# Moving the attention output projection into the spare half of the transpose bank and issuing it one step earlier

A Trainium2 kernel in raw Bass, reviewed for correctness before it was run.

## The reference

~~~python
import numpy as np
import jax
import jax.numpy as jnp
def _softmax(x, axis=-1):
    return jax.nn.softmax(x, axis=axis)
def _gelu(x):
    return jax.nn.gelu(x, approximate=True)
def _silu(x):
    return jax.nn.silu(x)
def _sigmoid(x):
    return jax.nn.sigmoid(x)
def _layernorm(x, axis=-1, eps=1e-05):
    m = jnp.mean(x, axis=axis, keepdims=True)
    v = jnp.var(x, axis=axis, keepdims=True)
    return (x - m) / jnp.sqrt(v + eps)
def _scatter_add(tgt, idx, src, axis=0):
    return tgt.at[idx].add(src)
def _segment_sum(src, seg, n):
    return jax.ops.segment_sum(src, seg, n)
kernel_name = 'mk_seq_postln_d1_jaxref_r4_f0de2a'
def setup_inputs(seed: int=0):
    np.random.seed(seed)
    _w = jnp.asarray
    def _L0_attn_setup():
        import jax, jax.numpy as jnp
        import numpy as np
        B, T, C = (4, 512, 256)
        H = 16
        D = C // H
        EPS = 1e-05
        def _rwkv_scan(r, k, v, w):
            b, t, c = r.shape
            wh = w.reshape(H, D)
            def split(u):
                return u.reshape(b, t, H, D).transpose(1, 0, 2, 3)
            rT, kT, vT = (split(r), split(k), split(v))
            def step(state, inp):
                kt, vt, rt = inp
                state = state * wh[None, :, :, None] + kt[..., :, None] * vt[..., None, :]
                out = jnp.einsum('bhij,bhj->bhi', state, rt)
                return (state, out)
            state0 = jnp.zeros((b, H, D, D), r.dtype)
            _, outs = jax.lax.scan(step, state0, (kT, vT, rT))
            return outs.transpose(1, 0, 2, 3).reshape(b, t, c)
        key = jax.random.key(seed)
        ks = jax.random.split(key, 14)
        std = 1.0 / np.sqrt(C)
        inp = {'x': jax.random.normal(ks[0], (B, T, C), jnp.float32), 'time_decay': jax.random.uniform(ks[1], (C,), jnp.float32, -0.1, -0.01), 'time_mix_k': jax.random.uniform(ks[2], (C,), jnp.float32, -0.1, 0.1), 'time_mix_v': jax.random.uniform(ks[3], (C,), jnp.float32, -0.1, 0.1), 'time_mix_r': jax.random.uniform(ks[4], (C,), jnp.float32, -0.1, 0.1), 'time_mix_g': jax.random.uniform(ks[5], (C,), jnp.float32, -0.1, 0.1), 'W_r': jax.random.normal(ks[6], (C, C), jnp.float32) * std, 'W_k': jax.random.normal(ks[7], (C, C), jnp.float32) * std, 'W_v': jax.random.normal(ks[8], (C, C), jnp.float32) * std, 'W_g': jax.random.normal(ks[9], (C, C), jnp.float32) * std, 'W_o': jax.random.normal(ks[10], (C, C), jnp.float32) * std, 'ln_gamma': jnp.ones((C,), jnp.float32), 'ln_beta': jnp.zeros((C,), jnp.float32)}
        return inp
    _L0_attn_in = _L0_attn_setup()
    def _L0_ffn_setup():
        import jax, jax.numpy as jnp
        import numpy as np
        BLOCK = 16
        _GRID = jnp.array([0.0, 0.5, 1.0, 1.5, 2.0, 3.0, 4.0, 6.0], dtype=jnp.float32)
        _MID = jnp.array([0.25, 0.75, 1.25, 1.75, 2.5, 3.5, 5.0], dtype=jnp.float32)
        def fp4_quant_dequant(x):
            shape = x.shape
            xb = x.reshape(shape[:-1] + (shape[-1] // BLOCK, BLOCK))
            scale = jnp.max(jnp.abs(xb), axis=-1, keepdims=True) / 6.0
            scale = jnp.maximum(scale, jnp.float32(1e-12))
            xn = xb / scale
            idx = jnp.searchsorted(_MID, jnp.abs(xn))
            q = _GRID[idx] * jnp.sign(xn) * scale
            return q.reshape(shape)
        def fp4_linear(x, w):
            xq = fp4_quant_dequant(x)
            wq = fp4_quant_dequant(w)
            return jnp.einsum('bsk,nk->bsn', xq, wq)
        key = jax.random.key(seed)
        k1, k2, k3, k4 = jax.random.split(key, 4)
        H, I = (256, 704)
        x = jax.random.normal(k1, (4, 1024, H), dtype=jnp.float32)
        w_gate = jax.random.normal(k2, (I, H), dtype=jnp.float32) * 0.02
        w_up = jax.random.normal(k3, (I, H), dtype=jnp.float32) * 0.02
        w_down = jax.random.normal(k4, (H, I), dtype=jnp.float32) * 0.02
        return {'x': x, 'w_gate': w_gate, 'w_up': w_up, 'w_down': w_down}
    _L0_ffn_in = _L0_ffn_setup()
    _d = {'L0_attn_x': _L0_attn_in['x'], 'L0_attn_time_decay': _L0_attn_in['time_decay'], 'L0_attn_time_mix_k': _L0_attn_in['time_mix_k'], 'L0_attn_time_mix_v': _L0_attn_in['time_mix_v'], 'L0_attn_time_mix_r': _L0_attn_in['time_mix_r'], 'L0_attn_time_mix_g': _L0_attn_in['time_mix_g'], 'L0_attn_W_r': _L0_attn_in['W_r'], 'L0_attn_W_k': _L0_attn_in['W_k'], 'L0_attn_W_v': _L0_attn_in['W_v'], 'L0_attn_W_g': _L0_attn_in['W_g'], 'L0_attn_W_o': _L0_attn_in['W_o'], 'L0_attn_ln_gamma': _L0_attn_in['ln_gamma'], 'L0_attn_ln_beta': _L0_attn_in['ln_beta'], 'L0_ffn_w_gate': _L0_ffn_in['w_gate'], 'L0_ffn_w_up': _L0_ffn_in['w_up'], 'L0_ffn_w_down': _L0_ffn_in['w_down']}
    _x0 = _d['L0_attn_x']
    _d['L0_attn_x'] = jax.random.normal(jax.random.fold_in(jax.random.key(seed), 1), (4, 1024, 256), dtype=_x0.dtype)
    del _x0
    return _d
def reference(L0_attn_x, L0_attn_time_decay, L0_attn_time_mix_k, L0_attn_time_mix_v, L0_attn_time_mix_r, L0_attn_time_mix_g, L0_attn_W_r, L0_attn_W_k, L0_attn_W_v, L0_attn_W_g, L0_attn_W_o, L0_attn_ln_gamma, L0_attn_ln_beta, L0_ffn_w_gate, L0_ffn_w_up, L0_ffn_w_down):
    def _L0_attn_ref(x, time_decay, time_mix_k, time_mix_v, time_mix_r, time_mix_g, W_r, W_k, W_v, W_g, W_o, ln_gamma, ln_beta):
        import jax, jax.numpy as jnp
        import numpy as np
        B, T, C = (4, 512, 256)
        H = 16
        D = C // H
        EPS = 1e-05
        def _rwkv_scan(r, k, v, w):
            b, t, c = r.shape
            wh = w.reshape(H, D)
            def split(u):
                return u.reshape(b, t, H, D).transpose(1, 0, 2, 3)
            rT, kT, vT = (split(r), split(k), split(v))
            def step(state, inp):
                kt, vt, rt = inp
                state = state * wh[None, :, :, None] + kt[..., :, None] * vt[..., None, :]
                out = jnp.einsum('bhij,bhj->bhi', state, rt)
                return (state, out)
            state0 = jnp.zeros((b, H, D, D), r.dtype)
            _, outs = jax.lax.scan(step, state0, (kT, vT, rT))
            return outs.transpose(1, 0, 2, 3).reshape(b, t, c)
        xx = jnp.concatenate([x[:, 1:2, :], x[:, :-1, :]], axis=1) - x
        xk = x + xx * time_mix_k
        xv = x + xx * time_mix_v
        xr = x + xx * time_mix_r
        xg = x + xx * time_mix_g
        r = xr @ W_r.T
        k = xk @ W_k.T
        v = xv @ W_v.T
        g = jax.nn.sigmoid(xg @ W_g.T)
        w = jnp.exp(-jnp.exp(time_decay))
        attn = _rwkv_scan(r, k, v, w)
        y = attn * g @ W_o.T
        mu = jnp.mean(y, axis=-1, keepdims=True)
        var = jnp.mean(jnp.square(y - mu), axis=-1, keepdims=True)
        return (y - mu) / jnp.sqrt(var + EPS) * ln_gamma + ln_beta
    def _L0_ffn_ref(x, w_gate, w_up, w_down):
        import jax, jax.numpy as jnp
        import numpy as np
        BLOCK = 16
        _GRID = jnp.array([0.0, 0.5, 1.0, 1.5, 2.0, 3.0, 4.0, 6.0], dtype=jnp.float32)
        _MID = jnp.array([0.25, 0.75, 1.25, 1.75, 2.5, 3.5, 5.0], dtype=jnp.float32)
        def fp4_quant_dequant(x):
            shape = x.shape
            xb = x.reshape(shape[:-1] + (shape[-1] // BLOCK, BLOCK))
            scale = jnp.max(jnp.abs(xb), axis=-1, keepdims=True) / 6.0
            scale = jnp.maximum(scale, jnp.float32(1e-12))
            xn = xb / scale
            idx = jnp.searchsorted(_MID, jnp.abs(xn))
            q = _GRID[idx] * jnp.sign(xn) * scale
            return q.reshape(shape)
        def fp4_linear(x, w):
            xq = fp4_quant_dequant(x)
            wq = fp4_quant_dequant(w)
            return jnp.einsum('bsk,nk->bsn', xq, wq)
        gate = fp4_linear(x, w_gate)
        y = fp4_linear(x, w_up)
        h = jax.nn.silu(gate) * y
        return fp4_linear(h, w_down)
    x = L0_attn_x
    x = _layernorm(x + _L0_attn_ref(x, L0_attn_time_decay, L0_attn_time_mix_k, L0_attn_time_mix_v, L0_attn_time_mix_r, L0_attn_time_mix_g, L0_attn_W_r, L0_attn_W_k, L0_attn_W_v, L0_attn_W_g, L0_attn_W_o, L0_attn_ln_gamma, L0_attn_ln_beta), axis=-1)
    x = _layernorm(x + _L0_ffn_ref(x, L0_ffn_w_gate, L0_ffn_w_up, L0_ffn_w_down), axis=-1)
    return x
_drawn_inputs = setup_inputs
def setup_inputs(seed=0):
    import zlib
    import numpy as np
    out = dict(_drawn_inputs(seed))
    spreads = {'L0_attn_ln_gamma': (1.0, 0.2), 'L0_attn_ln_beta': (0.0, 0.1)}
    factors = {'L0_attn_time_decay': 5.845}
    for name, (base, spread) in spreads.items():
        noise = np.random.default_rng([zlib.crc32(name.encode()), seed]).standard_normal(out[name].shape)
        drawn = base * np.exp(spread * noise) if base else spread * noise
        out[name] = jnp.asarray(drawn.astype(out[name].dtype))
    for name, factor in factors.items():
        out[name] = (out[name] * factor).astype(out[name].dtype)
    return out
~~~

## The kernel before

This version passed the check below.

Parts that the change does not touch are left out, as marked.

~~~python
from contextlib import ExitStack
import concourse.bass as bass
from concourse import mybir
F32 = mybir.dt.float32
F32R = mybir.dt.float32r
I32 = mybir.dt.int32
ALU = mybir.AluOpType
ACT = mybir.ActivationFunctionType
AX = mybir.AxisListType
P = 128
B, T, C = 4, 1024, 256
HEADS, D = 16, 16
HID = 704
BLK = 16
KC = C // P
TPB = T // P
MID = P // 2 - 1
NH = (HID + P - 1) // P
HPAD = NH * P
HH = HID // 2
QUADS = HEADS // 4
EPS = 1e-5
TWO_UP = 0x40800000
ROUND_UP = 0x0B400000
ROUND = 1.5 * 2.0 ** 22
BELOW = 1.0 - 2.0 ** -23
R, V, G, K = range(4)
XR = 8
SAFE_DECAY = 1.0
SCAN = 6
FFN = 1
LAG_MAX = 7 + FFN
TAB, LN, LN2, QN = 11, 8, 4, 7
class Tile:
    def __init__(self, b, c, back=0):
# ... lines 36 to 79 left out
def build(nc, x, time_decay, mix_k, mix_v, mix_r, mix_g, w_r, w_k, w_v, w_g, w_o, gamma, beta,
          w_gate, w_up, w_down, out):
    with ExitStack() as ctx:
        def sb(name, shape, dt=F32):
            return ctx.enter_context(nc.sbuf_tensor(name, shape, dt))[:]
        def sem(name):
            return ctx.enter_context(nc.semaphore(name))
        bank = [ctx.enter_context(nc.psum_tensor(f"bank{i}", [P, 512], F32))[:] for i in range(8)]
        B_T, B_PA, B_PB, B_S0, B_S1, B_O, B_GATE, B_UP = bank
        w_bank = (B_GATE, B_UP)
        s_bank = (B_PA, B_PB, B_S0, B_S1)
        ident = sb("ident", [P, P])
# ... lines 92 to 112 left out
        half_decay = sb("half_decay", [P, KC, 2 * D])
        gamma_b = sb("gamma_b", [P, C])
        beta_b = sb("beta_b", [P, C])
        proj_t = sb("proj_t", [P, 5, KC, C])
        late = sb("late", [P, 4 * HID + HH])
        gu_in = late[:, 0:2 * NH * C].rearrange("p (i j c) -> p i j c", i=2, j=NH)
# ... lines 119 to 147 left out
        state = sb("state", [P, 2, KC, 2 * D])
        attn = sb("attn", [P, 2, KC, P])
        u1 = sb("u1", [P, C])
        u = sb("u", [P, C])
        x1 = sb("x1", [P, TPB, C])
# ... lines 153 to 157 left out
        stats = sb("stats", [P, 3, 6])
        mv = sb("mv", [P, 3, 2])
        veps = sb("veps", [P, 3])
        rstd = sb("rstd", [P, 3])
# ... lines 162 to 190 left out
        x_tr, r_v_done, g_k_done, v_tr, s_done = (sem("x_tr"), sem("r_v_done"), sem("g_k_done"),
                                                 sem("v_tr"), sem("s_done"))
        o_done, u_done, wo_done, xq_tr, gu_done = (sem("o_done"), sem("u_done"), sem("wo_done"),
                                                  sem("xq_tr"), sem("gu_done"))
        h_tr, down_done = sem("h_tr"), sem("down_done")
# ... lines 196 to 200 left out
        x_mean, y_mean = sem("x_mean"), sem("y_mean")
        s_moved, sig_ready, xq_t_ready, h_t_ready = (sem("s_moved"), sem("sig_ready"),
                                                    sem("xq_t_ready"), sem("h_t_ready"))
        s_masked, gate_pow_ready, rstd_ready, rstd2_ready = (
            sem("s_masked"), sem("gate_pow_ready"), sem("rstd_ready"), sem("rstd2_ready"))
        xb_ready, state_ready, xq_ready, hq_ready = (sem("xb_ready"), sem("state_ready"),
                                                    sem("xq_ready"), sem("hq_ready"))
        shifted, mixed, kd_ready, attn_ready, s_added, s_half_ready = (
            sem("shifted"), sem("mixed"), sem("kd_ready"), sem("attn_ready"), sem("s_added"),
            sem("s_half_ready"))
        ln_step, xquant_step, hid_step, hquant_step, ln2_step = (
            sem("ln_step"), sem("xquant_step"), sem("hid_step"), sem("hquant_step"), sem("ln2_step"))
        y_ready, xq_copied = sem("y_ready"), sem("xq_copied")
        gu_hi_ready, gu_lo_ready = sem("gu_hi_ready"), sem("gu_lo_ready")
# ... lines 215 to 237 left out
        def _(sp):
# ... lines 239 to 242 left out
            sp.dma_start(td, time_decay.rearrange("(k p) -> p k", p=P),
                         allow_slow_non_contiguous=True).then_inc(small_in, 16)
            sp.dma_start(gamma_b, gamma.partition_broadcast(P)).then_inc(small_in, 16)
            sp.dma_start(beta_b, beta.partition_broadcast(P)).then_inc(small_in, 16)
            for c in range(2):
# ... lines 248 to 271 left out
        def _(pool):
# ... lines 273 to 290 left out
            def rstd_of(t, i, general):
                wait(pool, ln_step if i < 2 else ln2_step, t.count(LN if i < 2 else LN2,
                                                                  (3, 8, 4)[i]))
                if i:
# ... lines 295 to 297 left out
                if i:
                    ready = x_norm_ready if i == 1 else rstd2_ready
                    wait(pool, (rstd_ready, x_rstd, y_rstd)[i], t.count(1, 1))
                    if general:
                        g.tensor_tensor(nmr[:, i:i + 1], mv[:, i, 0:1], rstd[:, i:i + 1], ALU.mult
                                        ).then_inc((rstd_ready, x_mean, y_mean)[i], 1)
                        wait(pool, (rstd_ready, x_mean, y_mean)[i], t.count(1, 1))
                        g.tensor_tensor(nmr[:, i:i + 1], nmr[:, i:i + 1], minus, ALU.mult
                                        ).then_inc(ready, 1)
                    else:
                        g.tensor_scalar(nmr[:, i:i + 1], mv[:, i, 0:1], rstd[:, i:i + 1], -1.0,
                                        ALU.mult, ALU.mult).then_inc(ready, 1)
            def mask(t, q):
# ... lines 311 to 322 left out
            def step(tile, general):
# ... lines 324 to 343 left out
                if t is not None:
                    wait(pool, x_in[t.c], t.affine(16, 16))
                    wait(pool, ln_step, t.count(LN, 5 - 2 * LN))
                    g.tensor_tensor(xb[:, t.c % 2], x_tok[:, t.c], beta_b, ALU.add
                                    ).then_inc(xb_ready, 1)
# ... lines 349 to 396 left out
        def _(act):
# ... lines 398 to 404 left out
            def move_x(t):
                wait(act, x_tr, t.count(1, 1))
                wait(act, mixed, t.count(4, -4))
                s.copy(x_t[:, t.c % 2, :, 1:P + 1],
                       B_T[:, 0:C].rearrange("p (k n) -> p k n", k=KC)).then_inc(x_moved, 1)
                wait(act, x_moved, t.count(1, 1))
                prev = x_t[:, t.c % 2, :, 2:3] if t.c == 0 else x_t[:, (t.c + 1) % 2, :, P:P + 1]
# ... lines 412 to 421 left out
            for i in range(5):
                act.wait_ge(w_tr, i + 1)
                s.copy(proj_t[:, i].rearrange("p k c -> p (k c)"), w_bank[i % 2]).then_inc(w_moved, 1)
            def move_gate_up(m):
                n = 5 + 4 * m
# ... lines 427 to 451 left out
            def gate(t, i):
                wait(act, gu_done, t.count(2, i + 1))
                wait(act, hid_step, t.count(2, i - 1))
                s.activation(sig_h[:, i], B_GATE[:, 0:HH], ACT.Silu).then_inc(sig_ready, 1)
            def normalised(dst, src, i, sem):
                s.activation(dst, src, ACT.Identity, bias=nmr[:, i:i + 1], scale=rstd[:, i:i + 1]
                             ).then_inc(sem, 1)
            def step(tile, general):
                o_used, u_used = (attn_ready, attn_ready) if general else (o_done, u_done)
                ffn, x_slots = (0, 4) if general else (FFN, TPB)
                t = tile(0)
# ... lines 463 to 465 left out
                if t is not None:
                    wait(act, xq_tr, t.count(1, 1))
                    wait(act, gu_done, t.count(2, -2))
                    s.copy(xq_hi[:, t.c % 2], B_T[:, 0:C].rearrange("p (k n) -> p k n", k=KC)
                           ).then_inc(xq_copied, 1)
                t = tile(1)
# ... lines 472 to 509 left out
                if t is not None:
                    wait(act, v_tr, t.count(1, 1))
                    wait(act, u_used, t.count(1, -3))
                    s.copy(v_tok[:, t.c % 4], B_T[:, 0:C]).then_inc(v_tok_ready, 1)
                t = tile(4)
                if t is not None:
                    wait(act, x_norm_ready, t.count(1, 1))
                    wait(act, ln_step, t.count(LN, LN))
                    wait(act, ln2_step, t.count(LN2, 1 - x_slots * LN2))
                    wait(act, xquant_step, t.count(QN, 4 - x_slots * QN))
# ... lines 520 to 528 left out
        def _(pe):
            t_ = nc.tensor
            def transpose_x(t, general):
                wait(pe, x_in[t.c], t.affine(16, 16))
# ... lines 533 to 535 left out
                for k in range(KC):
                    mm = t_.transpose(B_T[:, k * P:(k + 1) * P],
                                      x_tok[:, t.c, k * P:(k + 1) * P], ident)
                mm.then_inc(x_tr, 1)
            pe.wait_ge(const_step, 6)
            transpose_x(Tile(0, 0), False)
            pe.wait_ge(exceeds_ready, 1)
            t_.matmul(B_PB[0:1, 0:KC], ones[:, 0:1], exceeds, start=True, stop=True
                      ).then_inc(exceeds_sum, 1)
            pe.wait_ge(tab_step, 8)
            for k in range(KC):
                mm = t_.transpose(B_O[:, k * P:(k + 1) * P], ipow_t[:, k], ident)
            mm.then_inc(ipow_tr, 1)
            pe.wait_ge(tab_step, TAB)
            for k in range(KC):
                mm = t_.matmul(B_S0[:, k * P:(k + 1) * P], block, diag[:, k],
                               start=True, stop=True)
            mm.then_inc(block_mm, 1)
# ... lines 554 to 556 left out
            for n in range(5):
                room(n)
                for k in range(KC):
                    for m in range(KC):
                        mm = t_.transpose(w_bank[n % 2][:, k * C + m * P:k * C + (m + 1) * P],
                                          w_in[:, n, m, k * P:(k + 1) * P], ident)
                mm.then_inc(w_tr, 1)
            def turn_gate_up(m):
                pe.wait_ge(q_ready, 3 * (m + 1))
                n = 5 + 4 * m
                for k in range(KC):
                    for lo, hi in ((0, 4), (4, NH)):
                        room(n)
                        for j in range(lo, hi):
                            rows = min(P, HID - j * P)
                            mm = t_.transpose(w_bank[n % 2][:, (j - lo) * P:(j - lo) * P + rows],
                                              gu_in[0:rows, m, j, k * P:(k + 1) * P],
                                              ident[0:rows, 0:rows])
                        mm.then_inc(w_tr, 1)
                        n += 1
            def turn_down():
                pe.wait_ge(q_ready, len(pieces))
                for j in range(NH):
                    n = 13 + j
                    room(n)
                    rows = min(P, HID - j * P)
                    for m in range(KC):
                        mm = t_.transpose(w_bank[n % 2][0:rows, m * P:(m + 1) * P],
                                          down_in[:, m, j * P:j * P + rows], ident)
                    mm.then_inc(w_tr, 1)
            def early(c, general):
                for stage, turn in enumerate((lambda: turn_gate_up(0), lambda: turn_gate_up(1),
                                              turn_down)):
                    if c == turn_at(stage, general):
                        if c >= 4:
                            pe.wait_ge(ln_step, LN * (c - 4) + 4)
                        turn()
                        pe.wait_ge(w_moved, (9, 13, 13 + NH)[stage])
                        if stage == 2:
                            pe.wait_ge(gu_lo_ready, 4)
            pe.wait_ge(w_moved, 5)
            pe.wait_ge(tabs_moved, 5)
            def scores_of(t):
                wait(pe, rv_ready, t.count(1, 2))
                wait(pe, r_par_ready, t.count(2, 4))
                wait(pe, tanh_ready, t.count(1, 2))
                wait(pe, kd_ready, t.count(1, 2))
                wait(pe, ln2_step, t.count(LN2, 1 - (5 + FFN) * LN2))
                wait(pe, h_t_ready, t.count(2, -8 - 2 * FFN))
                wait(pe, s_moved, t.count(QUADS, 0))
                for hf in range(KC):
                    for q in range(QUADS):
                        rows = slice(32 * q, 32 * q + 32)
                        mm = t_.matmul(s_bank[q][:, hf * 256:hf * 256 + 256],
                                       rv[rows, t.c % 4, 1, hf],
                                       r_par[rows, t.c % 2, hf].rearrange("p r n -> p (r n)"),
                                       start=True, stop=True, skip_group_check=True)
                        if hf == KC - 1:
                            mm.then_inc(s_done, 1)
            def sums_of(t):
                wait(pe, kd_ready, t.count(1, 1))
                wait(pe, v_tok_ready, t.count(1, 1))
                wait(pe, attn_ready, t.count(1, 0))
                wait(pe, s_added, t.affine(TPB - 1, t.c))
                for hf in range(KC):
                    for p in range(4):
                        rows = slice(32 * p, 32 * p + 32)
                        mm = t_.matmul(B_O[rows, 256 + 32 * hf:256 + 32 * hf + 32],
                                       v_tok[:, t.c % 4, hf * P + 32 * p:hf * P + 32 * p + 32],
                                       kd_pair(t.c % 4, 4 * hf + p),
                                       start=True, stop=True, skip_group_check=True)
                mm.then_inc(u_done, 1)
                if t.c:
                    wait(pe, state_ready, t.affine(TPB - 1, t.c))
                    for hf in range(KC):
                        for p in range(4):
                            rows = slice(32 * p, 32 * p + 32)
                            t_.matmul(B_O[rows, hf * P:(hf + 1) * P], state[rows, t.c % 2, hf],
                                      rv[rows, t.c % 4, 0, hf], start=(hf == 0), stop=False,
                                      skip_group_check=True)
            def outs_of(t):
                wait(pe, s_masked, t.count(QUADS, QUADS))
                for i in range(4):
                    hf, par = i // 2, i % 2
                    for q in range(QUADS):
                        row = 32 * q
                        h = 8 * hf + 2 * q + par
                        mm = t_.matmul(B_O[row:row + 32, hf * P:(hf + 1) * P],
                                       kd[:, t.c % 4, 32 * h:32 * h + 32], scores[:, t.c % 2, 4 * q + i],
                                       start=(t.c == 0 and i == 0), stop=(par == 1),
                                       skip_group_check=True)
                mm.then_inc(o_done, 1)
            def gate_up(t, i, ffn):
                if i == 0:
                    wait(pe, xq_t_ready, t.count(1, 1))
                    wait(pe, ln_step, t.count(LN, LN * (1 + ffn) + 4))
                wait(pe, sig_ready, t.count(2, i))
                wait(pe, hid_step, t.count(2, i))
                for b, o in ((B_GATE, 0), (B_UP, HID)):
                    parts = [(x, w, k) for x, w in ((xq_hi, gu_hi), (xq_hi, gu_lo), (xq_lo, gu_hi))
                             for k in range(KC)]
                    for n, (x, w, k) in enumerate(parts):
                        mm = t_.matmul(b[:, 0:HH], x[:, t.c % 2, k], w[:, k, o + i * HH:o + (i + 1) * HH],
                                       start=(n == 0), stop=(n == len(parts) - 1))
                mm.then_inc(gu_done, 1)
            def project_g(t):
                for m in range(KC):
                    for k in range(KC):
                        t_.matmul(B_PB[:, m * P:(m + 1) * P], proj_t[:, G, k, m * P:(m + 1) * P],
                                  mix[:, t.c % 2, G, k], start=(k == 0), stop=(k == KC - 1))
            def project_r_v(t, general):
                ffn = 0 if general else FFN
                wait(pe, mixed, t.count(4, 4))
                if not general:
                    wait(pe, h_t_ready, t.count(2, -10 - 2 * ffn))
                    wait(pe, s_moved, t.count(QUADS, 2 - 2 * QUADS))
                    wait(pe, tanh_ready, t.count(1, 0))
                    wait(pe, kd_ready, t.count(1, 0))
                    project_g(t)
                wait(pe, ln2_step, t.count(LN2, 1 - (6 + ffn) * LN2))
                wait(pe, h_t_ready, t.count(2, -10 - 2 * ffn))
                wait(pe, rv_ready, t.count(1, 0))
                if not general:
                    wait(pe, r_par_ready, t.count(2, 0))
                    wait(pe, s_moved, t.count(QUADS, 2 - 2 * QUADS))
                wait(pe, tanh_ready, t.count(1, 0))
                wait(pe, kd_ready, t.count(1, 0))
                for i in (R, V):
                    for m in range(KC):
                        for k in range(KC):
                            o = (i * KC + m) * P
                            mm = t_.matmul(B_PA[:, o:o + P], proj_t[:, i, k, m * P:(m + 1) * P],
                                           mix[:, t.c % 2, i, k], start=(k == 0), stop=(k == KC - 1))
                mm.then_inc(r_v_done, 1)
            def project_g_k(t, general):
                if general:
                    project_g(t)
                    for m in range(KC):
                        for k in range(KC):
                            mm = t_.matmul(B_PB[:, C + m * P:C + (m + 1) * P],
                                           proj_t[:, K, k, m * P:(m + 1) * P],
                                           mix[:, t.c % 2, K, k], start=(k == 0), stop=(k == KC - 1))
                else:
                    for k in range(KC):
                        mm = t_.matmul(B_PB[:, C:2 * C], mix[:, t.c % 2, K, k], proj_t[:, K, k],
                                       start=(k == 0), stop=(k == KC - 1))
                mm.then_inc(g_k_done, 1)
            def spread_heads(t):
                for hf in range(KC):
                    with pe.Fori(0, D) as j:
                        wait(pe, rv_ready, t.count(1, 1))
                        pe.wait_ge(scan_step, t.count(SCAN * KC * D, SCAN * D * hf) + SCAN * j + 2)
                        for b, i in ((B_S0, 1), (B_S1, 0)):
                            mm = t_.matmul(b[:, 0:P], select, rv[:, t.c % 4, i, hf], start=True, stop=True)
                        mm.then_inc(spread, 1)
            def step(tile, general):
                ffn = 0 if general else FFN
                t = tile(4)
                if t is not None and general:
                    spread_heads(t)
                t = tile(0)
                if t is not None and not t.first():
                    transpose_x(t, general)
                t = tile(4)
                if t is not None:
                    wait(pe, attn_ready, t.count(1, 1))
                    wait(pe, sig_ready, t.count(2, -2 - 2 * ffn))
                    wait(pe, ln_step, t.count(LN, 4 - LN))
                    for k in range(KC):
                        mm = t_.matmul(B_GATE[:, 0:C], attn[:, t.c % 2, k], proj_t[:, 4, k],
                                       start=(k == 0), stop=(k == KC - 1))
                    mm.then_inc(wo_done, 1)
                t = tile(5 + ffn)
                if t is not None:
                    wait(pe, xq_ready, t.count(1, 1))
                    wait(pe, v_tok_ready, t.count(1, 4 + ffn))
                    wait(pe, xq_t_ready, t.count(1, 0))
                    wait(pe, x_moved, t.count(1, 6 + ffn))
                    for k in range(KC):
                        mm = t_.transpose(B_T[:, k * P:(k + 1) * P],
                                          xq[:, t.c, k * P:(k + 1) * P], ident)
                    mm.then_inc(xq_tr, 1)
                t = tile(1)
                if t is not None:
                    project_r_v(t, general)
                    project_g_k(t, general)
                t = None if general else tile(3)
                if t is not None:
                    sums_of(t)
                    outs_of(t)
                t = None if general else tile(2)
                if t is not None:
                    scores_of(t)
                t = tile(5 + ffn)
                if t is not None:
                    gate_up(t, 0, ffn)
                t = tile(6 + ffn)
                if t is not None:
                    wait(pe, hq_ready, t.count(1, 1))
                    wait(pe, rv_ready, t.count(1, 6 + ffn))
                    if not general:
                        wait(pe, r_par_ready, t.count(2, 12 + 2 * ffn))
                        wait(pe, s_moved, t.count(QUADS, (4 + ffn) * QUADS + 2))
                    wait(pe, tanh_ready, t.count(1, 6 + ffn))
                    wait(pe, kd_ready, t.count(1, 6 + ffn))
                    wait(pe, ln2_step, t.count(LN2, 1 - LN2))
                    for j in range(NH):
                        b = B_PA if j < 4 else B_PB
                        mm = t_.transpose(b[:, (j % 4) * P:(j % 4 + 1) * P],
                                          hq[:, t.c % 2, j * P:(j + 1) * P], ident)
                    mm.then_inc(h_tr, 1)
                t = tile(1)
                if t is not None:
                    wait(pe, rv_ready, t.count(1, 1))
                    wait(pe, x_moved, t.count(1, 2))
                    wait(pe, xq_t_ready, t.count(1, -3 - ffn))
                    wait(pe, v_tok_ready, t.count(1, 0))
                    for k in range(KC):
                        mm = t_.transpose(B_T[:, k * P:(k + 1) * P], rv[:, t.c % 4, 1, k], ident)
                    mm.then_inc(v_tr, 1)
                t = tile(5 + ffn)
                if t is not None:
                    gate_up(t, 1, ffn)
                t = tile(6 + ffn)
                if t is not None:
                    for j in range(NH):
                        if j in (0, 4):
                            wait(pe, h_t_ready, t.count(2, 1 + j // 4))
                        mm = t_.matmul(B_PA[:, 0:C], hq_t[:, t.c % 2, j], down_t[:, j],
                                       start=(j == 0), stop=(j == NH - 1))
                    mm.then_inc(down_done, 1)
            pe.wait_ge(flag_ready, 2)
            either_path(pe, flag, lambda general: run_tiles(
                pe, lambda tile: step(tile, general), general,
                early=lambda c: early(c, general)))
        @blk.vector
        def _(dve):
            v = nc.vector
            def settle_dve(n):
                v.memset(idle[0:1, 4 + n:5 + n], 0.0)
            def chained(ins, sem, value):
                ins.then_inc(sem, 1)
                wait(dve, sem, value)
            def grid(k, src, dst, nb, scale, inv, mag, sem, at):
                rows = src.shape[0]
                s3, d3, m = blocks(src, nb), blocks(dst, nb), mag[0:rows, 0:nb * BLK]
                sc, iv = scale[0:rows, 0:nb], inv[0:rows, 0:nb]
                if k:
                    wait(dve, sem, at(k))
                if k == 0:
                    ins = v.tensor_reduce(sc, s3, AX.X, ALU.max, apply_absolute_value=True)
                elif k == 1:
                    ins = v.tensor_scalar(sc, sc, 1.0 / 6.0, 1e-12, ALU.mult, ALU.max)
                elif k == 2:
# ... lines 811 to 874 left out
            def early(c, general):
# ... lines 876 to 882 left out
                if c == 0 and general:
                    for n in range(0, len(pieces), 2):
                        weights(n)
                    for m in range(2):
                        low_parts(m)
            def norm(k, src, n, sem, t, first):
                if k:
                    wait(dve, sem, t.count(LN if n < 2 else LN2, first + k - 1))
                if k == 0:
                    v.bn_stats(stats[:, n], src).then_inc(sem, 1)
                elif k == 1:
                    settle_dve(n)
                    v.bn_aggr(mv[:, n], stats[:, n]).then_inc(sem, 1)
                else:
                    v.tensor_scalar(veps[:, n:n + 1], mv[:, n, 1:2], EPS, None, ALU.add
                                    ).then_inc(sem, 1)
            def scan_heads(t):
# ... lines 900 to 902 left out
                for hf in range(KC):
                    done = t.count(SCAN * KC * D, SCAN * D * hf)
                    wait(dve, attn_ready, t.count(1, 0))
                    v.memset(scan_sum[:, hf], 0.0).then_inc(scan_reset, 1)
                    with dve.Fori(0, D) as j:
# ... lines 908 to 929 left out
            def step(tile, general):
                ffn = 0 if general else FFN
                t0, t1, t3, t4 = (tile(lag) for lag in (0, 1, 3, 4))
                t5, t6, t7 = (tile(lag + ffn) for lag in (5, 6, 7))
                tx = t4 if general else tile(5)
                def mix_of(i):
                    if t0 is None:
                        return
                    if i == 0:
                        wait(dve, shifted, t0.count(1, 1))
                        wait(dve, r_v_done, t0.count(1, -1))
                        wait(dve, g_k_done, t0.count(1, -1))
                    for k in range(KC):
                        ins = v.scalar_tensor_tensor(
                            mix[:, t0.c % 2, i, k], shift[:, t0.c % 2, k], mu[:, i, k:k + 1],
                            x_t[:, t0.c % 2, k, 1:P + 1], ALU.mult, ALU.add)
                    ins.then_inc(mixed, 1)
                def xgrid(k):
                    if tx is None:
                        return
                    if k == 0:
                        wait(dve, x1_ready, tx.count(1, 1))
                        wait(dve, xq_ready, tx.count(1, 0))
                    grid(k, x1[:, tx.c], x_grid, C // BLK, x_scale, x_inv, x_mag, xquant_step,
                         lambda i: tx.count(QN, i))
                def hgrid(k):
                    if t6 is None:
                        return
                    if k == 0:
                        wait(dve, hid_step, t6.count(2, 2))
                        wait(dve, hq_ready, t6.count(1, 0))
                    grid(k, hid, h_grid, HID // BLK, h_scale, h_inv, h_mag, hquant_step,
                         lambda i: t6.count(QN, i))
                def norm1(k):
                    if t4 is not None:
                        if k == 0:
                            wait(dve, wo_done, t4.count(1, 1))
                        norm(k, B_GATE[:, 0:C], 0, ln_step, t4, 1)
                def norm2(k):
                    if t4 is not None:
                        if k == 0:
                            wait(dve, ln_step, t4.count(LN, 5))
                        norm(k, u, 1, ln_step, t4, 6)
                def norm3(k):
                    if t7 is not None:
                        if k == 0:
                            wait(dve, ln2_step, t7.count(LN2, 1))
                        norm(k, u2, 2, ln2_step, t7, 2)
                def gated(i):
                    if t5 is None:
                        return
                    if i == 0:
                        wait(dve, hquant_step, t5.count(QN, 0))
                    wait(dve, sig_ready, t5.count(2, i + 1))
                    v.tensor_tensor(hid[:, i * HH:(i + 1) * HH], sig_h[:, i], B_UP[:, 0:HH], ALU.mult
                                    ).then_inc(hid_step, 1)
                if t4 is not None and general:
                    scan_heads(t4)
                    dve.wait_ge(scan_step, t4.count(SCAN * KC * D, SCAN * KC * D) + 1)
                    wait(dve, gate_pow_ready, t4.count(1, 1))
                    wait(dve, wo_done, t4.count(1, -1))
                    v.tensor_tensor(attn[:, t4.c % 2], scan_sum, gate_pow[:, t4.c % 4], ALU.mult
                                    ).then_inc(attn_ready, 1)
                def xstep(k):
                    if not general:
                        xgrid(k)
                def gate_power():
                    if t1 is None:
                        return
                    wait(dve, attn_ready, t1.count(1, -3))
                    wait(dve, tanh_ready, t1.count(1, 1))
                    if general:
                        wait(dve, pow_reset, 1)
                    v.scalar_tensor_tensor(gate_pow[:, t1.c % 4], sig_g[:, t1.c % 2], 1.0, half_pow,
                                           ALU.add, ALU.mult).then_inc(gate_pow_ready, 1)
                hgrid(0)
                hgrid(1)
                if t7 is not None:
                    wait(dve, down_done, t7.count(1, 1))
                    wait(dve, y_ready, t7.count(1, 0))
                    v.tensor_tensor(u2, B_PA[:, 0:C], x1[:, t7.c], ALU.add).then_inc(ln2_step, 1)
                hgrid(2)
                norm3(0)
                norm1(0)
                hgrid(3)
                xstep(0)
                norm1(1)
                norm3(1)
                norm1(2)
                norm3(2)
                if t5 is not None:
                    wait(dve, xq_copied, t5.count(1, 1))
                    wait(dve, gu_done, t5.count(2, -2))
                    v.tensor_tensor(xq_lo[:, t5.c % 2],
                                    B_T[:, 0:C].rearrange("p (k n) -> p k n", k=KC),
                                    xq_hi[:, t5.c % 2].bitcast(F32), ALU.subtract
                                    ).then_inc(xq_t_ready, 1)
                if t4 is not None:
                    v.scalar_tensor_tensor(u1, B_GATE[:, 0:C], mv[:, 0, 0:1], gamma_b,
                                           ALU.subtract, ALU.mult).then_inc(ln_step, 1)
                hgrid(4)
                xstep(1)
                if t4 is not None:
                    wait(dve, ln_step, t4.count(LN, 4))
                    wait(dve, rstd_ready, t4.count(1, 1))
                    wait(dve, xb_ready, t4.count(1, 1))
                    wait(dve, x1_ready, t4.count(1, 0))
                    v.scalar_tensor_tensor(u, u1, rstd[:, 0:1], xb[:, t4.c % 2], ALU.mult, ALU.add
                                           ).then_inc(ln_step, 1)
                if t1 is not None:
                    wait(dve, g_k_done, t1.count(1, 1))
                    wait(dve, tanh_ready, t1.count(1, 1))
                    wait(dve, attn_ready if general else u_done, t1.count(1, -3))
                    if general:
                        v.tensor_copy(kd[:, t1.c % 4, 0:C], B_PB[:, C:2 * C]).then_inc(kd_ready, 1)
                    else:
                        v.tensor_tensor(heads(kd[:, t1.c % 4]),
                                        B_PB[:, C:2 * C].rearrange("p (a b i) -> p a b i", b=2, i=D),
                                        ipow.rearrange("p (a b i) -> p a b i", b=2, i=D), ALU.mult
                                        ).then_inc(kd_ready, 1)
                    if general:
                        gate_power()
                if general:
                    hgrid(5)
                    norm2(0)
                    hgrid(6)
                else:
                    hgrid(5)
                    hgrid(6)
                    norm2(0)
# ... lines 1060 to 1062 left out
                if t3 is not None and not general:
                    wait(dve, o_done, t3.count(1, 1))
                    wait(dve, u_done, t3.count(1, 1))
                    wait(dve, gate_pow_ready, t3.count(1, 1))
                    wait(dve, wo_done, t3.count(1, -1))
                    v.tensor_tensor(attn[:, t3.c % 2], B_O[:, 0:256].rearrange("p (k n) -> p k n", k=KC),
                                    gate_pow[:, t3.c % 4], ALU.mult).then_inc(attn_ready, 1)
                norm2(2)
                if moves:
# ... lines 1072 to 1114 left out
_INS = ["L0_attn_x", "L0_attn_time_decay", "L0_attn_time_mix_k", "L0_attn_time_mix_v",
# ... lines 1116 to 1118 left out
_OUTS = [((B, T, C), "float32")]
def kernel(**inputs):
# ... lines 1121 to 1126 left out
    for name in _INS:
        a = _np.ascontiguousarray(inputs[name])
        arrays[f"in_{name}_dram"] = a
        args.append(nc.dram_tensor(f"in_{name}_dram", a.shape, _mybir.dt.from_np(a.dtype), kind="ExternalInput").ap())
    for i, (shape, dtype) in enumerate(_OUTS):
        dt = _mybir.dt.from_np(_np.dtype(dtype))
        args.append(nc.dram_tensor(f"out_{i}_dram", shape, dt, kind="ExternalOutput").ap())
# ... lines 1134 to 1138 left out
~~~

## The change

The output projection `W_o` used to borrow the gate bank `B_GATE`, so it had to wait for the SiLU of an earlier tile, and `gate_up` and the weight turning had to wait for the first layer norm. The change puts its result in the unused columns `B_T[:, C:2 * C]` of the transpose bank and drops those cross waits. On the fast path the projection is issued as `project_out(tile(3))` at the end of the step that produces `attn`, so the next step's layer norm finds its input ready. The general path keeps it at `tile(4)` near the start of the step.

~~~diff
--- before.py
+++ after.py
@@ -587,10 +587,8 @@
             def early(c, general):
                 for stage, turn in enumerate((lambda: turn_gate_up(0), lambda: turn_gate_up(1),
                                               turn_down)):
                     if c == turn_at(stage, general):
-                        if c >= 4:
-                            pe.wait_ge(ln_step, LN * (c - 4) + 4)
                         turn()
                         pe.wait_ge(w_moved, (9, 13, 13 + NH)[stage])
                         if stage == 2:
                             pe.wait_ge(gu_lo_ready, 4)
@@ -645,12 +643,11 @@
                                        kd[:, t.c % 4, 32 * h:32 * h + 32], scores[:, t.c % 2, 4 * q + i],
                                        start=(t.c == 0 and i == 0), stop=(par == 1),
                                        skip_group_check=True)
                 mm.then_inc(o_done, 1)
-            def gate_up(t, i, ffn):
+            def gate_up(t, i):
                 if i == 0:
                     wait(pe, xq_t_ready, t.count(1, 1))
-                    wait(pe, ln_step, t.count(LN, LN * (1 + ffn) + 4))
                 wait(pe, sig_ready, t.count(2, i))
                 wait(pe, hid_step, t.count(2, i))
                 for b, o in ((B_GATE, 0), (B_UP, HID)):
                     parts = [(x, w, k) for x, w in ((xq_hi, gu_hi), (xq_hi, gu_lo), (xq_lo, gu_hi))
@@ -700,8 +697,16 @@
                     for k in range(KC):
                         mm = t_.matmul(B_PB[:, C:2 * C], mix[:, t.c % 2, K, k], proj_t[:, K, k],
                                        start=(k == 0), stop=(k == KC - 1))
                 mm.then_inc(g_k_done, 1)
+            def project_out(t):
+                if t is not None:
+                    wait(pe, attn_ready, t.count(1, 1))
+                    wait(pe, ln_step, t.count(LN, 4 - LN))
+                    for k in range(KC):
+                        mm = t_.matmul(B_T[:, C:2 * C], attn[:, t.c % 2, k], proj_t[:, 4, k],
+                                       start=(k == 0), stop=(k == KC - 1))
+                    mm.then_inc(wo_done, 1)
             def spread_heads(t):
                 for hf in range(KC):
                     with pe.Fori(0, D) as j:
                         wait(pe, rv_ready, t.count(1, 1))
@@ -716,17 +721,10 @@
                     spread_heads(t)
                 t = tile(0)
                 if t is not None and not t.first():
                     transpose_x(t, general)
-                t = tile(4)
-                if t is not None:
-                    wait(pe, attn_ready, t.count(1, 1))
-                    wait(pe, sig_ready, t.count(2, -2 - 2 * ffn))
-                    wait(pe, ln_step, t.count(LN, 4 - LN))
-                    for k in range(KC):
-                        mm = t_.matmul(B_GATE[:, 0:C], attn[:, t.c % 2, k], proj_t[:, 4, k],
-                                       start=(k == 0), stop=(k == KC - 1))
-                    mm.then_inc(wo_done, 1)
+                if general:
+                    project_out(tile(4))
                 t = tile(5 + ffn)
                 if t is not None:
                     wait(pe, xq_ready, t.count(1, 1))
                     wait(pe, v_tok_ready, t.count(1, 4 + ffn))
@@ -748,9 +746,9 @@
                 if t is not None:
                     scores_of(t)
                 t = tile(5 + ffn)
                 if t is not None:
-                    gate_up(t, 0, ffn)
+                    gate_up(t, 0)
                 t = tile(6 + ffn)
                 if t is not None:
                     wait(pe, hq_ready, t.count(1, 1))
                     wait(pe, rv_ready, t.count(1, 6 + ffn))
@@ -773,11 +771,13 @@
                     wait(pe, v_tok_ready, t.count(1, 0))
                     for k in range(KC):
                         mm = t_.transpose(B_T[:, k * P:(k + 1) * P], rv[:, t.c % 4, 1, k], ident)
                     mm.then_inc(v_tr, 1)
+                if not general:
+                    project_out(tile(3))
                 t = tile(5 + ffn)
                 if t is not None:
-                    gate_up(t, 1, ffn)
+                    gate_up(t, 1)
                 t = tile(6 + ffn)
                 if t is not None:
                     for j in range(NH):
                         if j in (0, 4):
@@ -963,9 +963,9 @@
                 def norm1(k):
                     if t4 is not None:
                         if k == 0:
                             wait(dve, wo_done, t4.count(1, 1))
-                        norm(k, B_GATE[:, 0:C], 0, ln_step, t4, 1)
+                        norm(k, B_T[:, C:2 * C], 0, ln_step, t4, 1)
                 def norm2(k):
                     if t4 is not None:
                         if k == 0:
                             wait(dve, ln_step, t4.count(LN, 5))
@@ -1024,9 +1024,9 @@
                                     B_T[:, 0:C].rearrange("p (k n) -> p k n", k=KC),
                                     xq_hi[:, t5.c % 2].bitcast(F32), ALU.subtract
                                     ).then_inc(xq_t_ready, 1)
                 if t4 is not None:
-                    v.scalar_tensor_tensor(u1, B_GATE[:, 0:C], mv[:, 0, 0:1], gamma_b,
+                    v.scalar_tensor_tensor(u1, B_T[:, C:2 * C], mv[:, 0, 0:1], gamma_b,
                                            ALU.subtract, ALU.mult).then_inc(ln_step, 1)
                 hgrid(4)
                 xstep(1)
                 if t4 is not None:
~~~

## The check

The check is the build for the chip, then a run in the instruction-level simulator with its race detector on. The run must end, and the outputs must be finite and agree with the reference within bounds. The ways it can end:

A. it passes
B. a data race: two accesses to the same memory (SBUF, PSUM or DRAM) that nothing orders, a PSUM bank conflict among them
C. a semaphore race: a wait that different increments can meet, or an increment or clear that is not ordered with a wait and can change what the wait sees
D. deadlock or hang: instructions wait on each other for ever, whether the build finds the cycle, the simulator stops, or the run times out
E. NaN or inf turns up in an output or on the way
F. wrong values: finite, but they differ from the reference by more than the check allows
G. a read of memory that was never written or still holds another tile's data, or an access out of bounds
H. the build refuses the kernel: no space, an operand or instruction that the hardware rules do not allow, or a check of the builder such as low-precision accumulation
I. the chip stops the program with an error

## The review, before the run

**Data in `B_T[:, C:2 * C]`.** PE writes it in `project_out`. DVE reads it in `norm1(0)` and again in `u1`. The read follows `wait(dve, wo_done, t4.count(1, 1))`. The next write waits on `wait(pe, ln_step, t.count(LN, 4 - LN))`, which is the previous tile's `u1`. The bytes themselves are safe.

**`attn` slots.** There are two. DVE waits `wo_done, t3.count(1, -1)` before rewriting one, which is the projection two tiles back. Safe.

**Removed waits.** `gate_up` and `early` waited on `ln_step` only because the projection lived in `B_GATE`, which is also `w_bank[0]`. With the projection gone, `sig_ready` and `hid_step` still guard `B_GATE` and `B_UP`. Safe.

**Deadlock.** On the fast path PE now needs `attn_ready` for tile 3 before `gate_up(t, 1)`. The visible DVE work before `attn` in that step waits, among others, on `g_k_done`, `o_done`, `xq_copied` and the previous step's `wo_done`. PE's part of all of these comes before the new wait. The `ln_step` value is reached by `u1`, which also precedes `attn`. A cycle would need `gated(1)` ahead of `attn` in the omitted lines, which is unlikely.

**Accumulation bits.** Each output starts at `k == 0` and finishes at `k == KC - 1` with no other matmul in the bank between. Later transposes may clear bits but not data. Safe.

**Bank sharing in `B_T`: least trust.** Columns 0:256 and 256:512 of fp32 are one 2 KiB bank over all 128 partitions. The Trainium skill's PSUM page says two engines in the same bank and quadrant collide even at disjoint columns, reads against reads included. The bank must therefore be serialised as a whole.

The old code did this. The `xq` transpose waits on `v_tok_ready`, `xq_t_ready` and `x_moved`. The `v` transpose waits on `x_moved`, `xq_t_ready` and `v_tok_ready`. Elsewhere, the DVE `kd` read of `B_PB[:, C:2 * C]` waits on `tanh_ready`, apparently only to stay clear of the ACT read of the other half.

On the fast path, PE issues the `v` transpose with `mm.then_inc(v_tr, 1)` and then goes straight to `project_out(tile(3))`. ACT answers `v_tr` with `s.copy(v_tok[:, t.c % 4], B_T[:, 0:C])`. `project_out` waits only on `attn_ready` and `ln_step`, and neither follows this copy. `attn` for tile 3 needs `o_done`, `u_done`, `gate_pow_ready` and an older `wo_done`. All of these can be met before the `v` transpose of tile 1 is even issued. PE can write columns 256:512 while ACT reads columns 0:256. A wait on `v_tok_ready` for tile 1 is missing.

The reverse direction is open as well. In the next step, `transpose_x(tile(0))` and the `xq` transpose write `B_T[:, 0:C]`. Meanwhile DVE runs `bn_stats` on `B_T[:, C:2 * C]`. The visible transpose waits contain no `ln_step`, and the three omitted lines of `transpose_x` are unchanged, from a time when none was needed. The ACT `xq_hi` copy is likewise unordered against that `bn_stats`.

In the general path, `project_out(tile(4))` follows `transpose_x` directly while ACT's `move_x` reads `B_T[:, 0:C]`. That is the same fault.

A race detector that tracks banks should report the first of these once the pipeline holds enough tiles. The values would otherwise be right, since no bytes overlap.

**Numerics and shapes.** `B_T[:, C:2 * C]` is [128, 256], matching `u1` and `gamma_b`. The arithmetic is unchanged.

Chances: A 10%, B 82%, C 1%, D 3%, E 0.5%, F 1%, G 1%, H 1%, I 0.5%.

Forecast: B

## The result

The version failed with a data race.

~~~text
PsumBankConflict: PSUM bank conflict (core 0): Activation READ(bank0) and the earlier PE WRITE(bank0) both use PSUM bank 0, partitions 0-31, and nothing orders them: the earlier instruction is PE instruction #135 and engine Activation is only synchronized with PE instructions through #133. Two engines may not access one 2048-byte PSUM bank within the same 32-partition quadrant at the same time, reads included and whether or not their bytes overlap (here partitions 0-127 on PE and 0-127 on Activation): the bank is one single-ported RAM per partition and the hardware does not arbitrate. On trn2 the NEFF runs to completion and NRT reports TRAINIUM_NC_ERROR_TYPE_PSUM_COLLISION (NRT_EXEC_COMPLETED_WITH_ERR, code 1004), a colliding read can return corrupted data and a colliding Activation or DVE write is mostly dropped; measured for every pairing of a PE write, an Activation read or write and a DVE read or write in one block, clean across quadrants and across banks. Order the two with a semaphore wait, or put them on different banks. (neuron-cc's scheduler fences such pairs, in a pass concourse does not run; Tile serializes the accesses to each PSUM bank.)
Prior Instruction I-4446 :  PE Matmult out=[dt.float32@bank0_set+256:[[512, 128], [1, 256]]] in=[dt.float32@proj_t_set+2304:[[2560, 128], [1, 256]], dt.float32@attn_set+128:[[512, 128], [1, 128]]] start_tensor_calc=False stop_tensor_calc=True tile_size=(128, 128) tile_position=(0, 0)  update:S[wo_done]++1
Current Instruction I-1988 : ACT TensorCopy wait:S[v_tr]>=3 out=[dt.float32@v_tok_set+512:[[1024, 128], [1, 256]]] in=[dt.float32@bank0_set:[[512, 128], [1, 256]]]  update:S[v_tok_ready]++1
~~~

## The repair

A later version passed the same check. Against the failing version:

~~~diff
--- before.py
+++ after.py
@@ -593,18 +593,19 @@
                         if stage == 2:
                             pe.wait_ge(gu_lo_ready, 4)
             pe.wait_ge(w_moved, 5)
             pe.wait_ge(tabs_moved, 5)
             def scores_of(t):
                 wait(pe, rv_ready, t.count(1, 2))
                 wait(pe, r_par_ready, t.count(2, 4))
                 wait(pe, tanh_ready, t.count(1, 2))
                 wait(pe, kd_ready, t.count(1, 2))
+                wait(pe, ln_step, t.count(LN, 4 - 2 * LN))
                 wait(pe, ln2_step, t.count(LN2, 1 - (5 + FFN) * LN2))
                 wait(pe, h_t_ready, t.count(2, -8 - 2 * FFN))
                 wait(pe, s_moved, t.count(QUADS, 0))
                 for hf in range(KC):
                     for q in range(QUADS):
                         rows = slice(32 * q, 32 * q + 32)
                         mm = t_.matmul(s_bank[q][:, hf * 256:hf * 256 + 256],
                                        rv[rows, t.c % 4, 1, hf],
                                        r_par[rows, t.c % 2, hf].rearrange("p r n -> p (r n)"),
@@ -692,24 +693,26 @@
                         for k in range(KC):
                             mm = t_.matmul(B_PB[:, C + m * P:C + (m + 1) * P],
                                            proj_t[:, K, k, m * P:(m + 1) * P],
                                            mix[:, t.c % 2, K, k], start=(k == 0), stop=(k == KC - 1))
                 else:
                     for k in range(KC):
                         mm = t_.matmul(B_PB[:, C:2 * C], mix[:, t.c % 2, K, k], proj_t[:, K, k],
                                        start=(k == 0), stop=(k == KC - 1))
                 mm.then_inc(g_k_done, 1)
-            def project_out(t):
+            def project_out(t, general):
                 if t is not None:
                     wait(pe, attn_ready, t.count(1, 1))
                     wait(pe, ln_step, t.count(LN, 4 - LN))
+                    if not general:
+                        wait(pe, s_moved, t.count(QUADS, QUADS + 3))
                     for k in range(KC):
-                        mm = t_.matmul(B_T[:, C:2 * C], attn[:, t.c % 2, k], proj_t[:, 4, k],
+                        mm = t_.matmul(B_S0[:, 0:C], attn[:, t.c % 2, k], proj_t[:, 4, k],
                                        start=(k == 0), stop=(k == KC - 1))
                     mm.then_inc(wo_done, 1)
             def spread_heads(t):
                 for hf in range(KC):
                     with pe.Fori(0, D) as j:
                         wait(pe, rv_ready, t.count(1, 1))
                         pe.wait_ge(scan_step, t.count(SCAN * KC * D, SCAN * D * hf) + SCAN * j + 2)
                         for b, i in ((B_S0, 1), (B_S1, 0)):
                             mm = t_.matmul(b[:, 0:P], select, rv[:, t.c % 4, i, hf], start=True, stop=True)
@@ -717,19 +720,19 @@
             def step(tile, general):
                 ffn = 0 if general else FFN
                 t = tile(4)
                 if t is not None and general:
                     spread_heads(t)
                 t = tile(0)
                 if t is not None and not t.first():
                     transpose_x(t, general)
                 if general:
-                    project_out(tile(4))
+                    project_out(tile(4), general)
                 t = tile(5 + ffn)
                 if t is not None:
                     wait(pe, xq_ready, t.count(1, 1))
                     wait(pe, v_tok_ready, t.count(1, 4 + ffn))
                     wait(pe, xq_t_ready, t.count(1, 0))
                     wait(pe, x_moved, t.count(1, 6 + ffn))
                     for k in range(KC):
                         mm = t_.transpose(B_T[:, k * P:(k + 1) * P],
                                           xq[:, t.c, k * P:(k + 1) * P], ident)
@@ -767,19 +770,19 @@
                 if t is not None:
                     wait(pe, rv_ready, t.count(1, 1))
                     wait(pe, x_moved, t.count(1, 2))
                     wait(pe, xq_t_ready, t.count(1, -3 - ffn))
                     wait(pe, v_tok_ready, t.count(1, 0))
                     for k in range(KC):
                         mm = t_.transpose(B_T[:, k * P:(k + 1) * P], rv[:, t.c % 4, 1, k], ident)
                     mm.then_inc(v_tr, 1)
                 if not general:
-                    project_out(tile(3))
+                    project_out(tile(3), general)
                 t = tile(5 + ffn)
                 if t is not None:
                     gate_up(t, 1)
                 t = tile(6 + ffn)
                 if t is not None:
                     for j in range(NH):
                         if j in (0, 4):
                             wait(pe, h_t_ready, t.count(2, 1 + j // 4))
                         mm = t_.matmul(B_PA[:, 0:C], hq_t[:, t.c % 2, j], down_t[:, j],
@@ -958,19 +961,19 @@
                     if k == 0:
                         wait(dve, hid_step, t6.count(2, 2))
                         wait(dve, hq_ready, t6.count(1, 0))
                     grid(k, hid, h_grid, HID // BLK, h_scale, h_inv, h_mag, hquant_step,
                          lambda i: t6.count(QN, i))
                 def norm1(k):
                     if t4 is not None:
                         if k == 0:
                             wait(dve, wo_done, t4.count(1, 1))
-                        norm(k, B_T[:, C:2 * C], 0, ln_step, t4, 1)
+                        norm(k, B_S0[:, 0:C], 0, ln_step, t4, 1)
                 def norm2(k):
                     if t4 is not None:
                         if k == 0:
                             wait(dve, ln_step, t4.count(LN, 5))
                         norm(k, u, 1, ln_step, t4, 6)
                 def norm3(k):
                     if t7 is not None:
                         if k == 0:
                             wait(dve, ln2_step, t7.count(LN2, 1))
@@ -1019,19 +1022,19 @@
                 norm3(2)
                 if t5 is not None:
                     wait(dve, xq_copied, t5.count(1, 1))
                     wait(dve, gu_done, t5.count(2, -2))
                     v.tensor_tensor(xq_lo[:, t5.c % 2],
                                     B_T[:, 0:C].rearrange("p (k n) -> p k n", k=KC),
                                     xq_hi[:, t5.c % 2].bitcast(F32), ALU.subtract
                                     ).then_inc(xq_t_ready, 1)
                 if t4 is not None:
-                    v.scalar_tensor_tensor(u1, B_T[:, C:2 * C], mv[:, 0, 0:1], gamma_b,
+                    v.scalar_tensor_tensor(u1, B_S0[:, 0:C], mv[:, 0, 0:1], gamma_b,
                                            ALU.subtract, ALU.mult).then_inc(ln_step, 1)
                 hgrid(4)
                 xstep(1)
                 if t4 is not None:
                     wait(dve, ln_step, t4.count(LN, 4))
                     wait(dve, rstd_ready, t4.count(1, 1))
                     wait(dve, xb_ready, t4.count(1, 1))
                     wait(dve, x1_ready, t4.count(1, 0))
                     v.scalar_tensor_tensor(u, u1, rstd[:, 0:1], xb[:, t4.c % 2], ALU.mult, ALU.add
~~~

## Which parts matter

Each of these was run through the same check:

- only the part of the repair at lines 602 to 602 (from `wait(pe, ln2_step, t.count(LN2, 1 - (5 + FFN) * LN2))`) of the failing version: failed with a data race, as before
- only the part of the repair at lines 967 to 1028 (from `norm(k, B_T[:, C:2 * C], 0, ln_step, t4, 1)`) of the failing version: failed with a data race, as before
- the repair without its part at lines 602 to 602 (from `wait(pe, ln2_step, t.count(LN2, 1 - (5 + FFN) * LN2))`) of the failing version: failed with a data race ("PsumBankConflict: PSUM bank conflict (core 0): PE WRITE(bank3) and the earlier DVE READ(bank3) both use PSUM bank 3, partitions 0-31, and nothing orders them: the earlier instruction is DVE instruction #1386 and engine PE is only synchronized with DVE instructions through #1383. Two engines may not access one 2048-byte PSUM bank within the same 32-partition quadrant at the same time, reads included and whether or not their bytes overlap (here partitions 0-127 on DVE and 0-127 on PE): the bank is one single-ported RAM per partition and the hardware does n")
- the repair without its part at lines 705 to 706 (from `for k in range(KC):`) of the failing version: failed with a data race, as before
- the repair without its part at lines 967 to 1028 (from `norm(k, B_T[:, C:2 * C], 0, ln_step, t4, 1)`) of the failing version: read memory that it had not written, or went out of bounds ("RuntimeError: Attempt to read data for psum tensor bank0 (id: 1) accessed memory that's uninitialized")

## Why

**The fault.** The change moved the `W_o` result from `B_GATE` to `B_T[:, C:2 * C]`. `B_T` is the first entry of `bank`, so it is bank0 in the message. Its 512 fp32 columns are one 2 KiB bank, and columns 0:256 are still the landing place of the x, `xq` and V transposes, which the scalar engine and DVE then read. The waits in `project_out` cover bytes, not the bank.

**Order of events on the fast path.**
1. PE transposes V of `tile(1)` into `B_T[:, 0:C]` and issues `mm.then_inc(v_tr, 1)`.
2. PE goes on to `project_out(tile(3))`. It waits on `attn_ready` and `ln_step`, both raised by DVE, and then writes `B_T[:, C:2 * C]`.
3. The scalar engine, after `wait(act, v_tr, t.count(1, 1))`, runs `s.copy(v_tok[:, t.c % 4], B_T[:, 0:C])`.

Nothing puts step 3 before step 2. `attn` of tile 3 needs `o_done`, `u_done`, `gate_pow_ready` and an earlier `wo_done`, none of which follows this copy.

**The message fits.** `proj_t_set+2304` is `proj_t[:, 4, 1]`, since 4·512 + 256 = 2304. `attn_set+128` is slot 0, k = 1. The read waits for `v_tr` ≥ 3 and writes `v_tok_set+512`, slot 2. So tile index 2 at lag 1 meets tile index 0 at lag 3, in the same step. Activation is synchronised through PE #133, which fits the transpose that raises `v_tr`. The two projection matmuls would then be #134 and #135.

**The repair.** It moves the result to `B_S0[:, 0:C]`, bank3, and so takes the projection out of the transposes' bank. It cures the fault and does not merely silence the check.
- The line `mm = t_.matmul(B_S0[:, 0:C], ...)` removes the reported pair. Without its part the run failed with a data race, as before.
- The two readers, `norm(k, B_S0[:, 0:C], ...)` and `u1`, must follow. Without them the simulator reported an uninitialised read of bank0, because nothing writes those columns any more. Alone they change nothing useful: a data race, as before.
- `wait(pe, ln_step, t.count(LN, 4 - 2 * LN))` in `scores_of` protects the new home. `B_S0` is also `s_bank[2]`. For tile c the value is LN·(c−2)+4, which is `u1` of tile c−2, the last read of the result. Without this wait the tool reported a PE write against a DVE read on bank3. Alone it does not help.
- `wait(pe, s_moved, t.count(QUADS, QUADS + 3))` equals 4(c+1)+3. If the quads are moved in order, this means the third quad of the next tile has left `B_S0`. It lies next to the matmul line and was not run without it, so its own need rests on the code.

Passing `general` only lets that last wait be skipped on the general path. The waits that the change removed from `gate_up` and `early` are not restored, and the repaired version passed, so they are unrelated.

**Not settled.** The tool's message names one conflict. DVE `bn_stats` on `B_T` against the next step's transposes, the `xq_hi` copy against the same read, and the general path's `move_x` against `project_out(tile(4))` are unordered in the lines printed, but no run shows them. Keeping `B_T` and adding only a wait on `v_tok_ready` would order the reported pair and leave those open (not run).

## On a chip

It can do harm when the two accesses really overlap in time. The Trainium skill's PSUM page says that the hardware does not arbitrate two engines in one bank and quadrant, disjoint columns included: the run ends with status 1004 and a colliding read can return wrong data, which here would corrupt `v_tok`. That rests on the skill page and the tool message; no run on a chip is shown.

## The review in hindsight

The review was right, and it named the very pair that the tool printed: `project_out(tile(3))` against the copy into `v_tok[:, t.c % 4]`. Two steps decided it. The first treated columns 0:256 and 256:512 of `B_T` as one bank instead of stopping at "the bytes themselves are safe". The second listed what `attn` depends on and stated that neither `attn_ready` nor `ln_step` follows the scalar engine's copy.

One sentence is true but easy to misread. "A wait on `v_tok_ready` for tile 1 is missing" could be taken for a sufficient cure. The review's own next paragraph argues that it is not, since in the printed lines the later transposes and the `xq_hi` copy are also unordered against DVE's reads. The repair moved the result to another bank instead. The review's claims about those reads and about the general path remain untested by any run.

The deadlock question was left at "unlikely" because of omitted lines. The repaired version keeps `project_out` at the same place and passed, which supports that judgement.

## What to carry to other kernels

When a result moves into the spare columns of a PSUM bank, list every engine that touches any column of that bank and find the wait that orders each pair; free bytes are not a free bank. A wait on the last reader of the same bytes does not by itself order a reader of the other half.
After a move to a different bank, do the same for that bank's old users. Here the new home needed its own `ln_step` wait in `scores_of`, and the run without it failed with a new conflict on bank3.
